# A change to a kernel

A Trainium2 kernel in raw Bass. Each change is traced through the code before it is run; then its result is given, and at the end why.

## The inputs

From the reference program:

~~~python
kernel_name = 'mk_audio_tower_d2_tok_aud1d256_r4_42f6e2'
~~~

The reference program's inputs, by name, type and shape:

~~~text
x: float32 [16, 4096]
L0_attn_Q: float32 [8, 32, 64]
L0_attn_K: float32 [8, 32, 64]
L0_attn_VO: float32 [8, 64, 64]
L0_ffn_gate_w: float32 [64, 16]
L0_ffn_gate_b: float32 [16]
L0_ffn_w1: float32 [16, 64, 128]
L0_ffn_b1: float32 [16, 128]
L0_ffn_w2: float32 [16, 128, 64]
L0_ffn_b2: float32 [16, 64]
L0_ffn_gamma: float32 [64]
L0_ffn_beta: float32 [64]
L1_attn_Wqk: float32 [128, 64]
L1_attn_Wv: float32 [64, 64]
L1_attn_Wpos: float32 [8, 3]
L1_attn_bpos: float32 [8]
L1_attn_Wproj: float32 [64, 64]
L1_attn_bproj: float32 [64]
L1_attn_gating: float32 [8]
L1_ffn_router_w: float32 [8, 64]
L1_ffn_w1: float32 [8, 64, 64]
L1_ffn_b1: float32 [8, 64]
L1_ffn_w2: float32 [8, 64, 64]
L1_ffn_b2: float32 [8, 64]
~~~

## The kernel

This version passes the check below. Parts that the changes do not touch are left out, as marked.

~~~python
from contextlib import ExitStack
import numpy as np
import concourse.bass as bass
from concourse import mybir
ALU = mybir.AluOpType
ACT = mybir.ActivationFunctionType
AX = mybir.AxisListType
F32 = mybir.dt.float32
F32R = mybir.dt.float32r
BF16 = mybir.dt.bfloat16
U32 = mybir.dt.uint32
P = 128
B, SIG = 16, 4096
UP = 4
WIN = 64
NW = 255
HOP = WIN // UP
# ... lines 18 to 20 left out
D = WIN
WALL = 16 * P + 4 * P
Q0, K0, V0 = 0, 256, 512
GATE, ROUTER = slice(0, 16), slice(16, 24)
# ... lines 25 to 27 left out
NT = 2 * B
H = 8
PAIRS = H // 2
UNITS = B * PAIRS
CH = 8
TC = NT // CH
# ... lines 34 to 39 left out
def bc(ap, shape):
    return ap.broadcast_to(shape)
def span(start, n):
    return slice(start, start + n) if isinstance(start, int) else bass.ds(start, n)
class Chain:
    def __init__(self, eng, sem):
        self.eng, self.sem, self.n, self.base = eng, sem, 0, 0
# ... lines 47 to 58 left out
def tower(nc, x, taps, consts, w_raw, gate_b0, w1_01, b1_0, w2_0, b2_0, gamma,
          split_sel, wpos, wproj, bproj, b1_1, w2_1, b2_1, out):
    with ExitStack() as ctx:
        def sb(name, shape, dt=F32):
            return ctx.enter_context(nc.sbuf_tensor(name, shape, dt))
        ps = ctx.enter_context(nc.psum_tensor("ps", [P, 8, 512], F32))
        res = sb("res", [P, NT, D])
# ... lines 66 to 68 left out
        columns = [xab[:, k, 0:B].rearrange("p b q -> p (b q)").rearrange("p (c q) -> p c q", c=CH) for k in range(2)]
        cst = sb("cst", [P, consts.shape[1]])
        ident_b = sb("ident_b", [P, P], BF16)
        fold = sb("fold", [P, D])
# ... lines 73 to 84 left out
        b1s = [sb("b1s0", [P, 16]), sb("b1s1", [P, 4])]
        w2s = [sb("w2s0", [P, 16, D]), sb("w2s1", [P, 4, D])]
        wall = sb("wall", [P, WALL])
# ... lines 88 to 95 stand in the diff
        column_rest = [big[:, 6144 + 512 * n:6144 + 512 * n + 512] for n in range(2)]
        o_id = 0
# ... lines 98 to 100 left out
        o_sel1 = o_dist + 2 * 256
        o_neg = o_sel1 + 4 * 2 * 64
        o_cmp = o_neg + 1
        ident = cst[:, o_id:o_id + P]
        cmp = cst[:, o_cmp:o_cmp + 4 * HS]
        dft = cst[:, o_dft:o_dft + P]
        iota = cst[:, o_iota:o_iota + 16]
# ... lines 108 to 110 left out
        def sem(name):
            held.append(nc.alloc_semaphore(name))
            return held[-1]
        def phase(program):
            program()
            nc.clear_and_free_semaphores(held)
            held.clear()
            nc.all_engine_barrier()
        def chain(eng, name):
            return Chain(eng, sem(name))
# ... lines 121 to 283 left out
                def _(pool):
                    link = chain(pool, "tok_pool")
                    nc.gpsimd.memset(wps[:], 0.0).then_inc(s_wz, 1)
                    link(nc.gpsimd.memset(xab[:, :, B], 0.0))
                    pool.wait_ge(s_cst, 16)
                    link(nc.gpsimd.tensor_copy(ident_b[:], ident))
                    link(nc.gpsimd.tensor_tensor(fold[:], ident[:, 0:D], ident[:, D:P], ALU.add))
                @block.tensor
                def _(pe):
                    def turn(g):
                        for c in range(4):
                            pair = z[:, g // 2, 8 * (g % 2) + 2 * c:8 * (g % 2) + 2 * c + 2].rearrange("p b j -> p (b j)")
                            last = nc.tensor.transpose(ps[:, g, P * c:P * c + P], pair, ident)
                        last.then_inc(s_tr, 1)
# ... lines 298 to 316 left out
                    sem(f"{tag}_{n}") for n in ("turned", "x_hi", "x_hi_again", "x_rest", "x_mid", "x_lo"))
            def turn(self, pe, c):
                if c >= 2:
                    pe.wait_ge(self.s_r, c - 1)
                for k in range(TC):
                    last = nc.tensor.transpose(ps[:, c % 2, P * k:P * k + P], x2[:, TC * c + k].rearrange("p a d -> p (a d)"), ident)
                last.then_inc(self.s_tr, 1)
# ... lines 324 to 343 left out
        class RowParts:
            RING = 4
# ... lines 346 to 371 left out
            def columns_out(self, dve, c):
                dve.wait_ge(self.s_tr, c + 1)
                for k in range(2):
                    nc.vector.tensor_copy(columns[k][:, c], self.turned[:, c % self.RING, k]).then_inc(self.s_col, 1)
        def attention_prep0():
# ... lines 377 to 388 left out
            with nc.Block() as block:
# ... lines 390 to 392 left out
                    def normed(c):
                        q = slice(TC * c, TC * c + TC)
                        nc.vector.tensor_tensor(xr[:, c], xc[:, q], bc(sd[:, q].unsqueeze(2), [P, TC, D]), ALU.mult).then_inc(s_x, 1)
# ... lines 396 to 429 left out
                def _(pe):
                    for c in range(CH):
                        rows.turn(pe, c)
# ... lines 433 to 451 stand in the diff
                        sp.dma_start(dst, src).then_inc(s_w, 16)
                        n += 16
                    sp.wait_ge(s_w, n)
# ... lines 455 to 487 left out
            def normed(self, out_, tiles, t):
                return nc.vector.tensor_scalar(out_, tiles, self.both[:, t, 0:1], self.rs[:, t:t + 1], ALU.subtract, ALU.mult)
            def scale_twice(self, dve, i, out_, tiles):
                dve.wait_ge(self.s_rs, i + 1)
                for t in range(self.n):
                    last = self.normed(out_[:, t], bc(tiles[:, t].unsqueeze(1), [P, 2, D]), t)
                self.link(last)
# ... lines 495 to 767 left out
                    def weigh(r, R):
                        pool.wait_ge(s_inv, R + 1)
                        nc.gpsimd.tensor_tensor(e_sb[r % 4], e_sb[r % 4], bc(inverse[r % 4].unsqueeze(3), [P, 2, 2, 256]), ALU.mult).then_inc(s_A, 1)
# ... lines 771 to 792 left out
        v1 = [mid[:, 512 * n:512 * n + 512].rearrange("p (c h s) -> p c h s", c=2, h=H) for n in range(2)]
        posv = mid[:, 1024:1024 + 2048].rearrange("p (t b d) -> p t b d", t=2, b=B)
# ... lines 795 to 1035 stand in the diff
            def take(n, dt=F32):
                a = big[:, pos[0]:pos[0] + n]
# ... lines 1038 to 1040 left out
            parts = [take(384, BF16).rearrange("p (s q) -> p s q", s=3) for _ in range(2)]
# ... lines 1042 to 1061 left out
            Y = ps[:, 6, 384:512].rearrange("p (t d) -> p t d", t=2)
# ... lines 1063 to 1066 left out
            s_st, s_q, s_k = (sem("L1_" + n) for n in ("stacked", "q_in_sbuf", "k_in_sbuf"))
            s_S, s_max, s_mhl, s_mtp, s_qm = (sem("L1_" + n) for n in ("scores", "max", "max_parts", "max_turned", "q_with_max"))
            s_T, s_E, s_v, s_PV, s_O = (sem("L1_" + n) for n in ("turned_scores", "exps", "values_padded", "outputs", "outputs_in_sbuf"))
            s_OT, s_otr, s_bl, s_oTp, s_oT, s_y, s_fin = (sem("L1_" + n) for n in (
                "outputs_turned", "turned_outputs_read", "blended", "blend_turned", "blend_in_sbuf", "projected", "added"))
# ... lines 1072 to 1077 stand in the diff
                return slice(64 * j, 64 * j + 64)
            with nc.Block() as block:
                @block.tensor
                def _(pe):
# ... lines 1082 to 1167 left out
                    pe.wait_ge(s_k, 1)
                    stack(0, 1)
                    scores(0)
                    for k in range(2 * PAIRS):
                        slot(0, k)
# ... lines 1173 to 1180 stand in the diff
                        act.wait_ge(s_st, U + 1)
                        if not isinstance(U, int) or U >= 4:
                            act.wait_ge(s_T, U - 3)
                        nc.scalar.activation(qs[k % 4], QS, ACT.Copy).then_inc(s_q, 1)
                        nc.scalar.activation(ks[k % 4], KS, ACT.Identity, bias=cst[:, o_neg:o_neg + 1]).then_inc(s_k, 1)
                    def high(b, par):
                        act.wait_ge(s_qkp, b + 1)
                        if not isinstance(b, int) or b >= 2:
                            act.wait_ge(s_st, PAIRS * (b - 1))
                        nc.scalar.activation(parts[par][:, 0], QK, ACT.Copy).then_inc(s_hi, 1)
                    def slot(j, k, do=("unit", "exp", "o")):
# ... lines 1192 to 1210 left out
                        if p == 2 and (not known or b >= 2):
# ... lines 1212 to 1214 left out
                            nc.scalar.activation(oT_sb, BT, ACT.Copy).then_inc(s_oT, 1)
# ... lines 1216 to 1218 left out
                    for j in range(2):
                        for k in range(2 * PAIRS):
                            slot(j, k)
# ... lines 1222 to 1229 stand in the diff
                    def remains(b, par):
                        dve.wait_ge(s_hi, b + 1)
                        if not isinstance(b, int) or b >= 2:
                            dve.wait_ge(s_parts, b - 1)
                        nc.vector.tensor_tensor(rest[par], QK, parts[par][:, 0], ALU.subtract).then_inc(s_rest, 1)
                    def maxima(U, k):
                        dve.wait_ge(s_S, U + 1)
                        nc.vector.tensor_reduce(mx[k % 2], S[:, :, :, 0:NW], AX.X, ALU.max).then_inc(s_max, 1)
                    def max_parts(U, k):
                        dve.wait_ge(s_max, U + 1)
                        if not isinstance(U, int) or U >= 2:
                            dve.wait_ge(s_mtp, U - 1)
                        m = mhl[k % 2].rearrange("p t (j c) -> p t j c", j=2)[:, :, :, ROWS:ROWS + 2]
# ... lines 1243 to 1248 stand in the diff
                        par, p = at(k)
                        b = 2 * j + par
                        if "unit" in do:
# ... lines 1252 to 1255 left out
                            nc.vector.tensor_tensor(qm[k % 2], qs[k % 4], MT, ALU.add).then_inc(s_qm, 1)
                            max_parts(U + 1, k + 1)
                        if p == 0 and "unit" in do:
                            remains(b + 1, (par + 1) % 2)
                        if p == 1 and (not known or b >= 3):
# ... lines 1261 to 1267 stand in the diff
                            link(nc.vector.tensor_tensor(rgate, rinv, omg, ALU.mult))
                            if not known or b >= 2:
                                dve.wait_ge(s_oTp, b - 1)
                            nc.vector.tensor_tensor(blend.rearrange("p t (h d) -> p t h d", h=H), by_head[:, :, :, 0:HS - 1],
                                                    bc(rgate.unsqueeze(3), [P, 2, H, D // H]), ALU.mult).then_inc(s_otr, 1)
                        if p == 3 and (not known or b >= 2):
                            dve.wait_ge(s_y, b - 1)
                            rs = res[:, span(2 * (b - 2), 2)]
                            nc.vector.tensor_tensor(rs, rs, Y, ALU.add).then_inc(s_fin, 1)
                            dve.wait_ge(s_fin, b - 1)
                    for n in range(2):
                        nc.vector.memset(mhl[n], 0.0).then_inc(s_zero, 1)
                    nc.vector.memset(zero, 0.0).then_inc(s_zero, 1)
                    dve.wait_ge(s_zero, 2)
                    norm.start()
                    remains(0, 0)
                    maxima(0, 0)
                    max_parts(0, 0)
# ... lines 1286 to 1295 stand in the diff
                    def fetch(b, par):
                        if not isinstance(b, int) or b >= 2:
                            pool.wait_ge(s_qkp, b - 1)
                        nc.gpsimd.tensor_copy(xs[par], xab[:, :, b]).then_inc(s_xs, 1)
                    def split(b, par):
                        pool.wait_ge(s_rest, b + 1)
                        if not isinstance(b, int) or b >= 2:
                            pool.wait_ge(s_st, PAIRS * (b - 1))
                        nc.gpsimd.tensor_tensor(parts[par][:, 1], rest[par], bc(zero, [P, 256]), ALU.add).then_inc(s_md, 1)
# ... lines 1305 to 1315 left out
                    def slots(b, par):
# ... lines 1317 to 1323 left out
                        if not known or b + 3 <= B:
# ... lines 1325 to 1330 stand in the diff
                    split(0, 0)
                    pad(0, 0)
                    fetch(2, 0)
                    pool.wait_ge(norm.s_nh, 1)
# ... lines 1335 to 1341 left out
                    norm.root(pool, B - 3)
# ... lines 1343 to 1348 stand in the diff
            RING = 4
# ... lines 1350 to 1357 left out
            ct = [take(512) for _ in range(2)]
            hid = [[take(512) for _ in range(2)] for _ in range(2)]
# ... lines 1360 to 1362 left out
            yy = take(TC * D).rearrange("p (t d) -> p t d", t=TC)
            lg, comb, pick = (take(TC * E).rearrange("p (t e) -> p t e", t=TC) for _ in range(3))
            v8 = take(8 * TC).rearrange("p (t e) -> p t e", t=TC)
            i8 = take(8 * TC).bitcast(U32).rearrange("p (t e) -> p t e", t=TC)
            idx = take(2 * TC).rearrange("p (t e) -> p t e", t=TC)
            wts = take(4 * TC).rearrange("p (e t) -> p e t", e=4)
# ... lines 1369 to 1395 left out
                    def logits(c, q):
                        pe.wait_ge(s_xc, c + 1)
                        if not isinstance(c, int) or c >= 1:
                            pe.wait_ge(s_ct, c)
                        for k in range(TC):
                            last = nc.tensor.matmul(R[:, E * k:E * k + E], xc[q][0:D, P * k:P * k + P], gates[0:D, GATE], start=True, stop=True)
                        last.then_inc(s_lg, 1)
                    def weights(c):
                        pe.wait_ge(s_comb, c + 1)
                        if not isinstance(c, int) or c >= 2:
                            pe.wait_ge(s_tot, c - 1)
                        for k in range(TC):
                            last = nc.tensor.transpose(R[0:E, P * k:P * k + P], comb[:, k], ident)
                        last.then_inc(s_ctp, 1)
# ... lines 1410 to 1465 left out
                    def columns_out(c, q):
                        act.wait_ge(s_tr, c + 1)
                        if not isinstance(c, int) or c >= 2:
                            act.wait_ge(s_h, DUOS * (c - 1))
                        nc.scalar.activation(xc[q], X, ACT.Copy).then_inc(s_xc, 1)
                    def gap(c):
                        act.wait_ge(s_dv, c + 1)
                        nc.scalar.activation(wts[:, 0], wts[:, 0], ACT.Exp).then_inc(s_ex, 1)
                    def weights(c, q):
                        act.wait_ge(s_ctp, c + 1)
                        if not isinstance(c, int) or c >= 2:
                            act.wait_ge(s_cd, 16 * (c - 1))
                        nc.scalar.activation(ct[q][0:E], R[0:E], ACT.Copy).then_inc(s_ct, 1)
# ... lines 1479 to 1555 left out
                        def spread():
                            link(times(comb, 0))
                            link(times(pick, 1))
                            nc.vector.tensor_tensor(comb, comb, pick, ALU.add).then_inc(s_comb, 1)
# ... lines 1560 to 1698 left out
        def attention_prep1():
# ... lines 1700 to 1708 left out
            with nc.Block() as block:
# ... lines 1710 to 1768 left out
                def _(dve):
# ... lines 1770 to 1793 left out
                    for h in range(H):
                        dve.wait_ge(s_pvt, h + 1)
                        shape = [P, 2, B, D // H]
# ... lines 1797 to 1808 left out
        phase(tokens)
        phase(attention_prep0)
# ... lines 1811 to 1819 stand in the diff
    pos = (np.arange(n, dtype=f) / f(n - 1)) * f(SIG - 1)
    i0 = np.floor(pos)
# ... lines 1822 to 1838 left out
    ident = np.eye(P, dtype=f)
# ... lines 1840 to 1844 left out
    iota = np.tile(np.arange(16), (P, 1))
# ... lines 1846 to 1869 left out
def kernel(**inputs):
# ... lines 1871 to 1880 left out
    feeds = {
# ... lines 1882 to 1887 left out
        "split_sel": stack_table(), "wpos": wpos,
# ... lines 1889 to 1895 stand in the diff
    for name, v in feeds.items():
# ... lines 1897 to 1903 left out
~~~

## The check

Each version is built for the chip and then run in the instruction-level simulator with its race detector on. The run must end, and the outputs must be finite and agree with the reference within bounds. A version can fail by a data race, a semaphore race, a deadlock, NaN or inf, wrong values, a read of memory that it has not written, or a refusal by the build. The simulator fills memory that was never written with NaN and refuses most reads of bytes that still belong to an earlier tile.

## Change 1, to the kernel above

~~~diff
--- before.py
+++ after.py
@@ -88,8 +88,8 @@
         wst = [wall[:, 0:16 * P], wall[:, 16 * P:WALL]]
         gates = sb("gates", [P, 24])
         b2s = sb("b2s", [P, 8])
-        b2p = sb("b2p", [P, 3, D], BF16)
-        selb = sb("selb", [P, 8, P], BF16)
+        b2p = sb("b2p", [3 * 32, D], BF16)
+        selb = sb("selb", [3 * 8, 4, P], BF16)
         big = sb("big", [P, 8 * 2048])
         mid = sb("mid", [P, 6 * 1024])
         x2 = big[:, 11264:15872].rearrange("p (t a d) -> p t a d", t=NT + TC, a=2)
@@ -433,19 +433,21 @@
                 @block.gpsimd
                 def _(pool):
                     link = chain(pool, "a0_pool")
-                    link(nc.gpsimd.memset(b2p[:], 0.0))
                     pool.wait_ge(s_b2, 16)
-                    raw_b, rest_b = (mid[0:24, 4096 + D * n:4096 + D * n + D] for n in range(2))
-                    hi, md, lo = (b2p[0:24, n] for n in range(3))
+                    raw_b, rest_b = (mid[0:96, 4096 + D * n:4096 + D * n + D] for n in range(2))
+                    hi, md = (mid[0:96, 4224 + D * n // 2:4224 + D * n // 2 + D // 2].bitcast(BF16) for n in range(2))
                     link(nc.gpsimd.tensor_copy(hi, raw_b))
                     link(nc.gpsimd.tensor_tensor(rest_b, raw_b, hi, ALU.subtract))
                     link(nc.gpsimd.tensor_copy(md, rest_b))
-                    link(nc.gpsimd.tensor_tensor(lo, rest_b, md, ALU.subtract))
+                    link(nc.gpsimd.tensor_copy(b2p[0:32], raw_b[0:32]))
+                    link(nc.gpsimd.tensor_copy(b2p[32:64], rest_b[32:64]))
+                    link(nc.gpsimd.tensor_tensor(b2p[64:96], rest_b[64:96], md[64:96], ALU.subtract))
+                    link(nc.gpsimd.tensor_copy(selb[0:24].rearrange("p e f -> p (e f)"), cst[0:24, o_sel1:o_sel1 + 4 * P]))
                     for c in range(CH):
                         rows.low(pool, c)
                 @block.sync
                 def _(sp):
-                    sp.dma_start(mid[0:24, 4096:4096 + D], b2_1).then_inc(s_b2, 16)
+                    sp.dma_start(mid[0:96, 4096:4096 + D], b2_1).then_inc(s_b2, 16)
                     sp.wait_ge(s_b2, 16)
                     n = 0
                     for dst, src in ((w2s[0][:], w2_0), (w2s[1][:], w2_1), (bprojb[:], bproj), (gb[:], gamma_beta), (b2s[:], b2_0), (wall[:], w1_01)):
@@ -795,241 +797,8 @@
         omg = mid[:, 5120:5136].rearrange("p (t h) -> p t h", t=2)
         xcol = big[:, 0:4096].rearrange("p (c q) -> p c q", c=CH)
         ct = big[:, 4096:6144].bitcast(BF16).rearrange("p (c q) -> p c q", c=CH)
-        mo = big[:, 6144:16384]
-        def experts_prep1():
-            E = 8
-            E3 = 3 * E
-            t = "m1_"
-            lg = mo[:, 1024:1024 + NT * E].rearrange("p (t e) -> p t e", t=NT)
-            v8 = mo[:, 1536:1792].rearrange("p (t e) -> p t e", t=NT)
-            i8 = mo[:, 1792:2048].bitcast(U32).rearrange("p (t e) -> p t e", t=NT)
-            idx = mo[:, 2048:2112].rearrange("p (t e) -> p t e", t=NT)
-            wts = mo[:, 2112:2112 + 4 * NT].rearrange("p (e t) -> p e t", e=4)
-            comb = mo[:, 2304:2304 + NT * E].rearrange("p (t e) -> p t e", t=NT)
-            pick = mo[:, 2816:2816 + NT * E].rearrange("p (t e) -> p t e", t=NT)
-            c3 = mo[:, 3328:3328 + NT * 3 * E // 2].bitcast(BF16).rearrange("p (t s e) -> p t s e", t=NT, s=3)
-            s_lg, s_lc = sem(t + "logits"), sem(t + "logits_out")
-            s_dv, s_ex, s_c3, s_ctp, s_ct, s_zero = (sem(t + n) for n in ("gap", "gap_exp", "parts", "weights_turned", "weights_ready", "weights_zeroed"))
-            s_tr, s_xc = sem(t + "turned"), sem(t + "columns")
-            half = NT // 2
-            with nc.Block() as block:
-                @block.tensor
-                def _(pe):
-                    for c in range(CH + 3):
-                        if c < CH:
-                            if c >= 2:
-                                pe.wait_ge(s_xc, c - 1)
-                            for k in range(TC):
-                                last = nc.tensor.transpose(ps[:, c % 2, P * k:P * k + P], x2[:, TC * c + k].rearrange("p a d -> p (a d)"), ident)
-                            last.then_inc(s_tr, 1)
-                        if c >= 3:
-                            d = c - 3
-                            pe.wait_ge(s_xc, d + 1)
-                            if d >= 2:
-                                pe.wait_ge(s_lc, d - 1)
-                            for k in range(TC):
-                                last = nc.tensor.matmul(ps[:, 2 + d % 2, E * k:E * k + E], xcol[0:D, d, P * k:P * k + P], gates[0:D, ROUTER], start=True, stop=True)
-                            last.then_inc(s_lg, 1)
-                    for c in range(CH):
-                        pe.wait_ge(s_c3, 2 * c // CH + 1)
-                        if c >= 2:
-                            pe.wait_ge(s_ct, c - 1)
-                        bank = ps[0:E3, 6 + c % 2, 0:256].bitcast(BF16)
-                        for k in range(TC):
-                            last = nc.tensor.transpose(bank[:, P * k:P * k + P], c3[:, TC * c + k].rearrange("p s e -> p (s e)"), ident_b[:])
-                        last.then_inc(s_ctp, 1)
-                @block.scalar
-                def _(act):
-                    def gap(n):
-                        act.wait_ge(s_dv, n + 1)
-                        s = slice(half * n, half * n + half)
-                        nc.scalar.activation(wts[:, 0, s], wts[:, 0, s], ACT.Exp).then_inc(s_ex, 1)
-                    def weights(c):
-                        act.wait_ge(s_ctp, c + 1)
-                        act.wait_ge(s_zero, 1)
-                        nc.scalar.activation(ct[0:E3, c], ps[0:E3, 6 + c % 2, 0:256].bitcast(BF16), ACT.Copy).then_inc(s_ct, 1)
-                    for c in range(CH):
-                        act.wait_ge(s_tr, c + 1)
-                        nc.scalar.activation(xcol[:, c], ps[:, c % 2], ACT.Copy).then_inc(s_xc, 1)
-                    for n in range(2):
-                        gap(n)
-                    for c in range(CH):
-                        weights(c)
-                @block.vector
-                def _(dve):
-                    link = chain(dve, t + "dve")
-                    def best(c):
-                        dve.wait_ge(s_lg, c + 1)
-                        tl = slice(TC * c, TC * c + TC)
-                        lp = ps[:, 2 + c % 2, 0:TC * E].rearrange("p (t e) -> p t e", t=TC)
-                        nc.vector.tensor_copy(lg[:, tl], lp).then_inc(s_lc, 1)
-                        dve.wait_ge(s_lc, c + 1)
-                        for n in range(TC * c, TC * c + TC):
-                            last = nc.vector.max(v8[:, n], lg[:, n])
-                        link(last)
-                        for n in range(TC * c, TC * c + TC):
-                            last = nc.vector.max_index(i8[:, n], v8[:, n], lg[:, n])
-                        link(last)
-                    def difference(n):
-                        s = slice(half * n, half * n + half)
-                        nc.vector.tensor_tensor(wts[:, 0, s], v8[:, s, 1], v8[:, s, 0], ALU.subtract).then_inc(s_dv, 1)
-                        link(nc.vector.tensor_copy(idx[:, s], i8[:, s, 0:2]))
-                    def combine(n):
-                        s = slice(half * n, half * n + half)
-                        shape = [P, half, E]
-                        where = lambda dst, i: nc.vector.tensor_tensor(dst[:, s], bc(iota[:, 0:E].unsqueeze(1), shape), bc(idx[:, s, i].unsqueeze(2), shape), ALU.is_equal)
-                        link(where(comb, 0))
-                        link(where(pick, 1))
-                        dve.wait_ge(s_ex, n + 1)
-                        link(nc.vector.tensor_scalar(wts[:, 1, s], wts[:, 0, s], 1.0, None, ALU.add))
-                        link(nc.vector.reciprocal(wts[:, 2, s], wts[:, 1, s]))
-                        link(nc.vector.tensor_tensor(wts[:, 3, s], wts[:, 0, s], wts[:, 2, s], ALU.mult))
-                        for i, dst in ((0, comb), (1, pick)):
-                            link(nc.vector.tensor_tensor(dst[:, s], dst[:, s], bc(wts[:, 2 + i, s].unsqueeze(2), shape), ALU.mult))
-                        link(nc.vector.tensor_tensor(comb[:, s], comb[:, s], pick[:, s], ALU.add))
-                        link(nc.vector.tensor_copy(c3[:, s, 0], comb[:, s]))
-                        link(nc.vector.tensor_tensor(pick[:, s], comb[:, s], c3[:, s, 0], ALU.subtract))
-                        link(nc.vector.tensor_copy(c3[:, s, 1], pick[:, s]))
-                        nc.vector.tensor_tensor(c3[:, s, 2], pick[:, s], c3[:, s, 1], ALU.subtract).then_inc(s_c3, 1)
-                    for c in range(CH + 3):
-                        if c >= 3:
-                            best(c - 3)
-                        if c == 3 + CH // 2 - 1:
-                            difference(0)
-                    difference(1)
-                    combine(0)
-                    combine(1)
-                @block.gpsimd
-                def _(pool):
-                    link = chain(pool, t + "pool")
-                    nc.gpsimd.memset(ct, 0.0).then_inc(s_zero, 1)
-                    pool.wait_ge(s_zero, 1)
-                    link(nc.gpsimd.memset(selb[:], 0.0))
-                    link(nc.gpsimd.tensor_copy(selb[0:E3, 0:4].rearrange("p e f -> p (e f)"), cst[0:E3, o_sel1:o_sel1 + 4 * P]))
-        def experts1():
-            NS = 4
-            GROUPS = NS // 2
-            t = "e1_"
-            hid = [mo[:, 512 * n:512 * n + 512] for n in range(4)]
-            wgt = [mo[:, 2048 + 512 * n:2560 + 512 * n] for n in range(4)]
-            y_sb = mo[:, 4096:4608]
-            yy = mo[:, 4608:4864].rearrange("p (t d) -> p t d", t=TC)
-            s_h, s_hid, s_cb, s_wgt, s_w2 = (sem(t + n) for n in ("hidden", "activated", "weights_spread", "weighted", "second_done"))
-            s_ysb, s_yt, s_fin, s_out = (sem(t + n) for n in ("sum_in_sbuf", "sum_turned", "added", "stored"))
-            H1, CB, Y, YT = (lambda g, n: ps[:, 2 * g + n]), (lambda n: ps[:, 4 + n]), ps[:, 6], ps[:, 7]
-            link = chain(nc.vector, t + "dve")
-            with nc.Block() as block:
-                @block.tensor
-                def _(pe):
-                    def hidden(c, g, s):
-                        if not isinstance(s, int) or s >= 2:
-                            pe.wait_ge(s_hid, s - 1)
-                        for n in range(2):
-                            half = slice(D * n, D * n + D)
-                            last = nc.tensor.matmul(H1(g, n), wst[1][half, P * (2 * g + n):P * (2 * g + n) + P], xcol[half, c], start=True, stop=True)
-                        last.then_inc(s_h, 1)
-                    def spread(c, g, s):
-                        if not isinstance(s, int) or s >= 1:
-                            pe.wait_ge(s_wgt, s)
-                        for n in range(2):
-                            last = nc.tensor.matmul(CB(n), selb[:, 2 * g + n], ct[:, c], start=True, stop=True)
-                        last.then_inc(s_cb, 1)
-                    def second(c, g, s):
-                        if g == 0 and (not isinstance(c, int) or c >= 1):
-                            pe.wait_ge(s_ysb, c)
-                        pe.wait_ge(s_wgt, s + 1)
-                        for n in range(2):
-                            last = nc.tensor.matmul(Y[D * n:D * n + D], w2s[1][:, 2 * g + n], wgt[2 * g + n], start=(g == 0), stop=(g == GROUPS - 1))
-                        if g == 0:
-                            for n in range(3):
-                                last = nc.tensor.matmul(Y[0:D], b2p[:, n], ct[:, c], start=False, stop=False)
-                        last.then_inc(s_w2, 1)
-                    def turn(c):
-                        pe.wait_ge(s_ysb, c + 1)
-                        if not isinstance(c, int) or c >= 1:
-                            pe.wait_ge(s_fin, c)
-                        for k in range(TC):
-                            last = nc.tensor.matmul(YT[:, D * k:D * k + D], y_sb[:, P * k:P * k + P], fold[:], start=True, stop=True)
-                        last.then_inc(s_yt, 1)
-                    def chunk(c, end):
-                        known = isinstance(c, int)
-                        s = GROUPS * c
-                        hidden(c, 1, s + 1)
-                        spread(c, 0, s)
-                        if not known or c >= 1:
-                            second(c - 1, 1, s - 1)
-                        if not end:
-                            hidden(c + 1, 0, s + 2)
-                        spread(c, 1, s + 1)
-                        if not known or c >= 1:
-                            turn(c - 1)
-                        second(c, 0, s)
-                    hidden(0, 0, 0)
-                    for c in range(CH):
-                        chunk(c, c == CH - 1)
-                    second(CH - 1, 1, GROUPS * CH - 1)
-                    turn(CH - 1)
-                @block.scalar
-                def _(act):
-                    def y_out(c):
-                        act.wait_ge(s_w2, GROUPS * (c + 1))
-                        if not isinstance(c, int) or c >= 1:
-                            act.wait_ge(s_yt, c)
-                        nc.scalar.activation(y_sb, Y, ACT.Copy).then_inc(s_ysb, 1)
-                    def chunk(c):
-                        known = isinstance(c, int)
-                        for g in range(GROUPS):
-                            s = GROUPS * c + g
-                            act.wait_ge(s_h, s + 1)
-                            if not known or s >= 2:
-                                act.wait_ge(s_wgt, s - 1)
-                            for n in range(2):
-                                last = nc.scalar.activation(hid[2 * g + n], H1(g, n), ACT.Gelu, bias=b1s[1][:, 2 * g + n:2 * g + n + 1])
-                            last.then_inc(s_hid, 1)
-                            if g == 0 and (not known or c >= 1):
-                                y_out(c - 1)
-                    chunk(0)
-                    with act.Fori(1, CH) as c:
-                        chunk(c)
-                    y_out(CH - 1)
-                @block.vector
-                def _(dve):
-                    link.eng = dve
-                    def finish(c):
-                        y = YT[:, 0:TC * D].rearrange("p (t d) -> p t d", t=TC)
-                        tl = span(TC * c, TC)
-                        dve.wait_ge(s_yt, c + 1)
-                        link(nc.vector.tensor_tensor(yy, y, x2[:, tl, 0], ALU.add))
-                        nc.vector.tensor_tensor(res[:, tl], res[:, tl], yy, ALU.add).then_inc(s_fin, 1)
-                    def chunk(c):
-                        known = isinstance(c, int)
-                        for g in range(GROUPS):
-                            s = GROUPS * c + g
-                            dve.wait_ge(s_hid, s + 1)
-                            dve.wait_ge(s_cb, s + 1)
-                            if not known or s >= 2:
-                                dve.wait_ge(s_w2, s - 1)
-                            for n in range(2):
-                                last = nc.vector.tensor_tensor(wgt[2 * g + n], hid[2 * g + n], CB(n), ALU.mult)
-                            last.then_inc(s_wgt, 1)
-                            if g == 1 and (not known or c >= 1):
-                                finish(c - 1)
-                    chunk(0)
-                    link.loop(chunk, 1, CH, 1)
-                    finish(CH - 1)
-                @block.sync
-                def _(sp):
-                    def store(c):
-                        sp.wait_ge(s_fin, c + 1)
-                        for tq in range(2):
-                            for first, n in ((0, 112), (112, 16 - tq)):
-                                src = res[first:first + n].rearrange("p (b t) d -> p b t d", t=2)
-                                sp.dma_start(out[bass.ds(2 * c, 2), P * tq + first:P * tq + first + n].rearrange("b w d -> w b d"),
-                                             src[:, bass.ds(2 * c, 2), tq]).then_inc(s_out, 16)
-                    with sp.Fori(0, CH) as c:
-                        store(c)
-                    sp.wait_ge(s_out, 16 * 4 * CH)
-        def attention1():
+        mo = big[:, 6144:11264]
+        def attention1_and_experts1():
             scale = (D // H) ** -0.5
             QUADS = 2
             pos = [0]
@@ -1072,6 +841,28 @@
             s_zero = sem("L1_max_zeroed")
             link = chain(nc.vector, "L1_dve")
             norm = TileNorm("L1", link, take(64), 2)
+            s_nx = sem("L1_next_normed")
+            E = 8
+            PART = 3 * E
+            half = NT // 2
+            c3 = mid[:, 3072:3072 + NT * 48].bitcast(BF16).rearrange("p (t r s) -> p t r s", t=NT, r=3)
+            small_work = lambda first, n: mid[:, first:first + n * NT].rearrange("p (t e) -> p t e", t=NT)
+            lg, comb = small_work(4608, E), small_work(4864, E)
+            v8, pick = small_work(5136, E), small_work(5392, E)
+            i8, idx = small_work(5648, E).bitcast(U32), small_work(5904, 2)
+            wts = mid[:, 5968:5968 + 4 * NT].rearrange("p (e t) -> p e t", e=4)
+            hid = [mo[:, 512 * n:512 * n + 512] for n in range(4)]
+            wgt = [mo[:, 2048 + 512 * n:2560 + 512 * n] for n in range(4)]
+            y_sb = mo[:, 4096:4608]
+            yy = mo[:, 4608:4864].rearrange("p (t d) -> p t d", t=TC)
+            GROUPS = 2
+            LOGIT_BANK, WEIGHT_BANK = (2, 3, 5, 7), (4, 6, 4, 5)
+            H1, CB, Y1, YT = (lambda g, n: ps[:, 2 * g + n]), (lambda n: ps[:, 4 + n]), ps[:, 6], ps[:, 7]
+            turned_weights = lambda d: ps[0:96, WEIGHT_BANK[d // 2], 256 * (d % 2):256 * (d % 2) + 256].bitcast(BF16)
+            s_tr, s_xc, s_lg, s_lc, s_dv, s_ex = (sem("e1_" + n) for n in ("x_turned", "x_columns", "logits", "logits_out", "gap", "gap_exp"))
+            s_c3, s_ctp, s_ct, s_pad3 = (sem("e1_" + n) for n in ("weight_parts", "weights_turned", "weights_ready", "weight_parts_zeroed"))
+            s_h, s_hid, s_cb, s_wgt, s_w2 = (sem("e1_" + n) for n in ("hidden", "activated", "weights_spread", "weighted", "second_done"))
+            s_ysb, s_yt, s_done, s_out = (sem("e1_" + n) for n in ("sum_in_sbuf", "sum_turned", "added", "stored"))
             def at(k):
                 return (k // PAIRS) % 2, k % PAIRS
             def head(j):
@@ -1173,8 +964,115 @@
                     with pe.Fori(1, B // 2) as j:
                         for k in range(2 * PAIRS):
                             slot(j, k)
-                    for k in range(2 * PAIRS):
-                        slot(B // 2, k, (("turned", "tail"), ("pv", "tail"))[k] if k < 2 else ("tail",))
+                    slot(B // 2, 0, ("turned", "tail"))
+                    slot(B // 2, 1, ("pv", "tail"))
+                    def x_turn(c):
+                        pe.wait_ge(s_nx, 2 * c + 2)
+                        if c < 2:
+                            pe.wait_ge(s_max, UNITS)
+                        else:
+                            pe.wait_ge(s_xc, c - 1)
+                        for k in range(TC):
+                            last = nc.tensor.transpose(ps[:, c % 2, P * k:P * k + P], x2[:, TC * c + k].rearrange("p a d -> p (a d)"), ident)
+                        last.then_inc(s_tr, 1)
+                    def logits(c):
+                        pe.wait_ge(s_xc, c + 1)
+                        if c < 2:
+                            pe.wait_ge(s_E, UNITS)
+                        elif c == 2:
+                            pe.wait_ge(s_k, UNITS)
+                        elif c == 3:
+                            pe.wait_ge(s_qm, UNITS)
+                        else:
+                            pe.wait_ge(s_lc, c - 3)
+                        for k in range(TC):
+                            last = nc.tensor.matmul(ps[:, LOGIT_BANK[c % 4], E * k:E * k + E], xcol[0:D, c, P * k:P * k + P], gates[0:D, ROUTER], start=True, stop=True)
+                        last.then_inc(s_lg, 1)
+                    def weights(d):
+                        pe.wait_ge(s_c3, d // 4 + 1)
+                        for k in range(TC):
+                            last = nc.tensor.transpose(turned_weights(d)[:, P * k:P * k + P], c3[:, TC * d + k].rearrange("p r s -> p (r s)"), ident_b[:])
+                        last.then_inc(s_ctp, 1)
+                    def hidden(c, g):
+                        s = GROUPS * c + g
+                        if s == 0:
+                            pe.wait_ge(s_xc, CH)
+                        elif s == 1:
+                            pe.wait_ge(s_lc, CH - 2)
+                        else:
+                            pe.wait_ge(s_hid, s - 1)
+                        for n in range(2):
+                            h = slice(D * n, D * n + D)
+                            last = nc.tensor.matmul(H1(g, n), wst[1][h, P * (2 * g + n):P * (2 * g + n) + P], xcol[h, c], start=True, stop=True)
+                        last.then_inc(s_h, 1)
+                    def spread(c, g):
+                        s = GROUPS * c + g
+                        pe.wait_ge(s_ct, 4 if s < 5 else CH)
+                        pe.wait_ge(s_lc, CH)
+                        if s >= 1:
+                            pe.wait_ge(s_wgt, s)
+                        for n in range(2):
+                            last = nc.tensor.matmul(CB(n), selb[:, 2 * g + n], ct[0:PART, c], start=True, stop=True)
+                        last.then_inc(s_cb, 1)
+                    def second(c, g):
+                        s = GROUPS * c + g
+                        if g == 0 and c >= 1:
+                            pe.wait_ge(s_ysb, c)
+                        pe.wait_ge(s_wgt, s + 1)
+                        for n in range(2):
+                            last = nc.tensor.matmul(Y1[D * n:D * n + D], w2s[1][:, 2 * g + n], wgt[2 * g + n], start=(g == 0), stop=(g == GROUPS - 1))
+                        if g == 0:
+                            last = nc.tensor.matmul(Y1[0:D], b2p[:], ct[0:96, c], start=False, stop=False)
+                        last.then_inc(s_w2, 1)
+                    def sum_turn(c):
+                        pe.wait_ge(s_ysb, c + 1)
+                        if c >= 1:
+                            pe.wait_ge(s_done, c)
+                        for k in range(TC):
+                            last = nc.tensor.matmul(YT[:, D * k:D * k + D], y_sb[:, P * k:P * k + P], fold[:], start=True, stop=True)
+                        last.then_inc(s_yt, 1)
+                    x_turn(0)
+                    x_turn(1)
+                    slot(B // 2, 2, ("tail",))
+                    logits(0)
+                    x_turn(2)
+                    slot(B // 2, 3, ("tail",))
+                    logits(1)
+                    x_turn(3)
+                    logits(2)
+                    x_turn(4)
+                    logits(3)
+                    x_turn(5)
+                    slot(B // 2, 6, ("tail",))
+                    logits(4)
+                    slot(B // 2, 7, ("tail",))
+                    x_turn(6)
+                    logits(5)
+                    x_turn(7)
+                    logits(6)
+                    logits(7)
+                    hidden(0, 0)
+                    pe.wait_ge(s_O, QUADS * B)
+                    pe.wait_ge(s_fin, B)
+                    for d in range(4):
+                        weights(d)
+                    for c in range(CH):
+                        hidden(c, 1)
+                        spread(c, 0)
+                        if c >= 1:
+                            second(c - 1, 1)
+                        if c == 2:
+                            pe.wait_ge(s_wgt, GROUPS * c + 1)
+                            for d in range(4, CH):
+                                weights(d)
+                        if c < CH - 1:
+                            hidden(c + 1, 0)
+                        spread(c, 1)
+                        if c >= 1:
+                            sum_turn(c - 1)
+                        second(c, 0)
+                    second(CH - 1, 1)
+                    sum_turn(CH - 1)
                 @block.scalar
                 def _(act):
                     def stack_out(U, k):
@@ -1222,8 +1120,48 @@
                     with act.Fori(2, B // 2) as j:
                         for k in range(2 * PAIRS):
                             slot(j, k)
-                    for k in range(2 * PAIRS):
-                        slot(B // 2, k, ("exp", "o") if k == 0 else ("o",) if k < PAIRS else ())
+                    slot(B // 2, 0, ("exp", "o"))
+                    def columns_out(c):
+                        act.wait_ge(s_tr, c + 1)
+                        nc.scalar.activation(xcol[:, c], ps[:, c % 2], ACT.Copy).then_inc(s_xc, 1)
+                    def gap(n):
+                        act.wait_ge(s_dv, n + 1)
+                        tl = slice(half * n, half * n + half)
+                        nc.scalar.activation(wts[:, 0, tl], wts[:, 0, tl], ACT.Exp).then_inc(s_ex, 1)
+                    def weights(d):
+                        act.wait_ge(s_ctp, d // 2 * 2 + 2)
+                        nc.scalar.activation(ct[0:96, d], turned_weights(d), ACT.Copy).then_inc(s_ct, 1)
+                    def y_out(c):
+                        act.wait_ge(s_w2, GROUPS * (c + 1))
+                        if c >= 1:
+                            act.wait_ge(s_yt, c)
+                        nc.scalar.activation(y_sb, Y1, ACT.Copy).then_inc(s_ysb, 1)
+                    columns_out(0)
+                    slot(B // 2, 2, ("o",))
+                    for c in range(1, 6):
+                        columns_out(c)
+                    slot(B // 2, 6, ())
+                    gap(0)
+                    for c in range(6, CH):
+                        columns_out(c)
+                    for d in range(4):
+                        weights(d)
+                    gap(1)
+                    for c in range(CH):
+                        for g in range(GROUPS):
+                            s = GROUPS * c + g
+                            act.wait_ge(s_h, s + 1)
+                            if s >= 2:
+                                act.wait_ge(s_wgt, s - 1)
+                            for n in range(2):
+                                last = nc.scalar.activation(hid[2 * g + n], H1(g, n), ACT.Gelu, bias=b1s[1][:, 2 * g + n:2 * g + n + 1])
+                            last.then_inc(s_hid, 1)
+                            if g == 0 and c >= 1:
+                                y_out(c - 1)
+                            if g == 0 and c == 2:
+                                for d in range(4, CH):
+                                    weights(d)
+                    y_out(CH - 1)
                 @block.vector
                 def _(dve):
                     link.eng = dve
@@ -1243,6 +1181,12 @@
                         mt = mx[k % 2].rearrange("p j t -> p t j")
                         link(nc.vector.tensor_copy(m[:, :, :, 0], mt))
                         nc.vector.tensor_tensor(m[:, :, :, 1], mt, m[:, :, :, 0], ALU.subtract).then_inc(s_mhl, 1)
+                    def scale_twice(b):
+                        dve.wait_ge(norm.s_rs, b + 1)
+                        for t in range(2):
+                            last = norm.normed(x2[:, span(2 * b, 2)][:, t], bc(res[:, span(2 * b, 2)][:, t].unsqueeze(1), [P, 2, D]), t)
+                        last.then_inc(s_nx, 1)
+                        dve.wait_ge(s_nx, b + 1)
                     def slot(j, k, do=("unit",)):
                         U = 2 * PAIRS * j + k
                         known = isinstance(j, int)
@@ -1261,7 +1205,7 @@
                             norm.stats(res[:, span(2 * (b - 3), 2)])
                             norm.variance()
                         if p == 2 and (not known or b >= 3):
-                            norm.scale_twice(dve, b - 3, x2[:, span(2 * (b - 3), 2)], res[:, span(2 * (b - 3), 2)])
+                            scale_twice(b - 3)
                         if p == 3 and (not known or 1 <= b <= B):
                             dve.wait_ge(s_OT, b)
                             link(nc.vector.reciprocal(rinv, by_head[:, :, :, HS - 1]))
@@ -1286,10 +1230,85 @@
                     for j in range(2):
                         for k in range(2 * PAIRS):
                             slot(j, k)
-                    per = 2 * (4 + 2 + 1 + 2)
+                    per = 2 * (4 + 2 + 2)
                     link.loop(lambda j: [slot(j, k) for k in range(2 * PAIRS)], 2, B // 2, per)
-                    for k in range(2 * PAIRS + 3):
-                        slot(B // 2 + k // 8, k % 8, ())
+                    def best(c):
+                        dve.wait_ge(s_lg, c + 1)
+                        tl = slice(TC * c, TC * c + TC)
+                        lp = ps[:, LOGIT_BANK[c % 4], 0:TC * E].rearrange("p (t e) -> p t e", t=TC)
+                        nc.vector.tensor_copy(lg[:, tl], lp).then_inc(s_lc, 1)
+                        dve.wait_ge(s_lc, c + 1)
+                        for n in range(TC * c, TC * c + TC):
+                            last = nc.vector.max(v8[:, n], lg[:, n])
+                        link(last)
+                        for n in range(TC * c, TC * c + TC):
+                            last = nc.vector.max_index(i8[:, n], v8[:, n], lg[:, n])
+                        link(last)
+                    def difference(n):
+                        tl = slice(half * n, half * n + half)
+                        nc.vector.tensor_tensor(wts[:, 0, tl], v8[:, tl, 1], v8[:, tl, 0], ALU.subtract).then_inc(s_dv, 1)
+                        link(nc.vector.tensor_copy(idx[:, tl], i8[:, tl, 0:2]))
+                    def combine(n):
+                        tl = slice(half * n, half * n + half)
+                        shape = [P, half, E]
+                        where = lambda dst, i: nc.vector.tensor_tensor(dst[:, tl], bc(iota[:, 0:E].unsqueeze(1), shape), bc(idx[:, tl, i].unsqueeze(2), shape), ALU.is_equal)
+                        link(where(comb, 0))
+                        link(where(pick, 1))
+                        dve.wait_ge(s_ex, n + 1)
+                        link(nc.vector.tensor_scalar(wts[:, 1, tl], wts[:, 0, tl], 1.0, None, ALU.add))
+                        link(nc.vector.reciprocal(wts[:, 2, tl], wts[:, 1, tl]))
+                        link(nc.vector.tensor_tensor(wts[:, 3, tl], wts[:, 0, tl], wts[:, 2, tl], ALU.mult))
+                        for i, dst in ((0, comb), (1, pick)):
+                            link(nc.vector.tensor_tensor(dst[:, tl], dst[:, tl], bc(wts[:, 2 + i, tl].unsqueeze(2), shape), ALU.mult))
+                        link(nc.vector.tensor_tensor(comb[:, tl], comb[:, tl], pick[:, tl], ALU.add))
+                        thrice = lambda a: bc(a[:, tl].unsqueeze(2), [P, half, 3, E])
+                        hi, md, lo = (c3[:, tl, :, E * n:E * n + E] for n in range(3))
+                        if n == 0:
+                            dve.wait_ge(s_pad3, 1)
+                        link(nc.vector.tensor_copy(hi, thrice(comb)))
+                        link(nc.vector.tensor_tensor(pick[:, tl], comb[:, tl], hi[:, :, 0], ALU.subtract))
+                        link(nc.vector.tensor_copy(md, thrice(pick)))
+                        nc.vector.tensor_tensor(lo, thrice(pick), md, ALU.subtract).then_inc(s_c3, 1)
+                    def finish(c):
+                        y = YT[:, 0:TC * D].rearrange("p (t d) -> p t d", t=TC)
+                        tl = slice(TC * c, TC * c + TC)
+                        dve.wait_ge(s_yt, c + 1)
+                        link(nc.vector.tensor_tensor(yy, y, x2[:, tl, 0], ALU.add))
+                        nc.vector.tensor_tensor(res[:, tl], res[:, tl], yy, ALU.add).then_inc(s_done, 1)
+                    def weigh(c, g):
+                        s = GROUPS * c + g
+                        dve.wait_ge(s_hid, s + 1)
+                        dve.wait_ge(s_cb, s + 1)
+                        if s >= 2:
+                            dve.wait_ge(s_w2, s - 1)
+                        for n in range(2):
+                            last = nc.vector.tensor_tensor(wgt[2 * g + n], hid[2 * g + n], CB(n), ALU.mult)
+                        last.then_inc(s_wgt, 1)
+                    slot(B // 2, 1, ())
+                    best(0)
+                    slot(B // 2, 2, ())
+                    best(1)
+                    slot(B // 2, 3, ())
+                    best(2)
+                    slot(B // 2, 5, ())
+                    best(3)
+                    difference(0)
+                    slot(B // 2, 6, ())
+                    slot(B // 2, 7, ())
+                    slot(B // 2 + 1, 1, ())
+                    combine(0)
+                    slot(B // 2 + 1, 2, ())
+                    for c in range(4, CH):
+                        best(c)
+                    difference(1)
+                    for c in range(CH):
+                        weigh(c, 0)
+                        weigh(c, 1)
+                        if c == 0:
+                            combine(1)
+                        else:
+                            finish(c - 1)
+                    finish(CH - 1)
                 @block.gpsimd
                 def _(pool):
                     link_p = chain(pool, "L1_pool")
@@ -1325,6 +1344,7 @@
                             fetch(b + 3, 1 - par)
                         if not known or b >= 1:
                             add_pos(b - 1)
+                    nc.gpsimd.memset(c3, 0.0).then_inc(s_pad3, 1)
                     for b in range(2):
                         fetch(b, b)
                     pool.wait_ge(s_zero, 3)
@@ -1343,6 +1363,18 @@
                     add_pos(B - 1)
                     norm.root(pool, B - 2)
                     norm.root(pool, B - 1)
+                @block.sync
+                def _(sp):
+                    def store(c):
+                        sp.wait_ge(s_done, c + 1)
+                        for tq in range(2):
+                            for first, n in ((0, 112), (112, 16 - tq)):
+                                src = res[first:first + n].rearrange("p (b t) d -> p b t d", t=2)
+                                sp.dma_start(out[bass.ds(2 * c, 2), P * tq + first:P * tq + first + n].rearrange("b w d -> w b d"),
+                                             src[:, bass.ds(2 * c, 2), tq]).then_inc(s_out, 16)
+                    with sp.Fori(0, CH) as c:
+                        store(c)
+                    sp.wait_ge(s_out, 16 * 4 * CH)
         def experts0():
             E = 16
             DUOS = E // 2
@@ -1811,9 +1843,7 @@
         phase(attention0)
         phase(experts0)
         phase(attention_prep1)
-        phase(attention1)
-        phase(experts_prep1)
-        phase(experts1)
+        phase(attention1_and_experts1)
 def tap_table():
     f = np.float32
     n = (SIG - 1) * UP + 1
@@ -1889,7 +1919,7 @@
         "wproj": a["L1_attn_Wproj"].T, "bproj": a["L1_attn_bproj"][None],
         "b1_1": a["L1_ffn_b1"].reshape(4, P).T,
         "w2_1": a["L1_ffn_w2"].reshape(4, P, D).transpose(1, 0, 2),
-        "b2_1": np.concatenate([a["L1_ffn_b2"]] * 3),
+        "b2_1": np.tile(np.concatenate([a["L1_ffn_b2"]] * 3 + [np.zeros((8, D), np.float32)]), (3, 1)),
     }
     nc = _bacc.Bacc("TRN2", target_bir_lowering=False, num_devices=1)
     arrays, args = {}, []
~~~

### Trace

1. The diff, in order.
- Buffers: `b2p` becomes [96, 64] BF16 and `selb` [24, 4, 128] BF16.
- `attention_prep0` pool and sync: `b2_1` loads 96 rows into `mid[0:96, 4096:4160]`. Bias parts go to `b2p`, and `selb` is filled from `cst`.
- The bodies of `experts_prep1` and `experts1` go; `mo` shrinks to `big[:, 6144:11264]`.
- The merged function adds `c3`, `lg`, `comb`, `v8`, `pick`, `i8`, `idx`, `wts` in `mid`, and new semaphores.
- PE, ACT, DVE and pool tails are rewritten, a sync store is added, and `per` changes from 18 to 16.
- The phase list shrinks, and the host tiles `b2_1`.

2. Bias parts. The host stacks 3·8+8 = 32 rows three times: 96×64, equal to the DMA target. `raw_b` is 4096:4160, `rest_b` 4160:4224, `hi` 4224:4256 and `md` 4256:4288 in fp32 words; each bitcast gives 64 BF16. Row groups 0:32, 32:64 and 64:96 get hi, middle and low, each op reading and writing the same partitions, with `link` after each. All 96 rows of `b2p` are written. Whether prep0 keeps something else at `mid` 4224:4288 is in left-out lines.

3. `selb`. `cst[0:24, o_sel1:o_sel1 + 4 * P]` has 512 columns, the gap up to `o_neg` (4·2·64 = 512). The shape fits [24, 4·128]. PE reads `selb[:, 2*g+n]` with `ct[0:24, c]`, so K = 24 on both sides.

4. `mid` layout. `c3` is 32·48 = 1536 words, 3072:4608, viewed as (32, 3, 32) BF16. `lg` is 4608:4864, `comb` 4864:5120, `omg` keeps 5120:5136, `v8` 5136:5392, `pick` to 5648, `i8` to 5904, `idx` to 5968, `wts` to 6096, under 6144. No overlap with `posv` (ends 3072). The pad columns 24:32 come from `nc.gpsimd.memset(c3, 0.0).then_inc(s_pad3, 1)`, awaited in `combine(0)`. The transposed 96 rows thus match `b2p`: each of three copies holds hi, md, lo, zeros. All nine products are summed, as before.

5. `big` overlap. `xcol` is 0:4096, `ct` 4096:6144, and `mo` reaches 6144+4864 = 11008, below `x2` at 11264. These share space with `take` buffers. `columns_out(0)` waits on `s_tr`, incremented after PE's `slot(B // 2, 1, ("pv", "tail"))`. The Trainium skill's TensorE page says matmuls complete in program order, so the PE reads of `parts`, `qs`, `ks` and exps are over. Still live are, among others, outputs, `blend`, `oT_sb` and norm scratch; their offsets are left out, so whether they lie above 4096 cannot be read here. For `ct` and `mo`, PE passes `x_turn(7)` (`s_nx` 16, norm over) and `pe.wait_ge(s_fin, B)` before `weights(0)`; ACT's first gelu follows `weights(0..3)`. That part closes.

6. Is `s_max >= UNITS` enough for banks 0 and 1? `max_parts(U + 1, k + 1)` runs at U = 63 and waits for 65, so a dummy unit 64 exists and its maxima also read S. Suspicion: `x_turn(0)` overwrites S under `maxima(64)`. No line stands between the `qm` op and `max_parts`, so `maxima(64)` must precede `qm(63)` on DVE. The turned scores of unit 63, in PE `slot(B // 2, 0, ...)`, need the max from `s_qm` 64. That wait is among left-out lines, but the DVE queue is strict FIFO, so `s_qm` 64 follows the read. This closes on that dependence.

7. DVE tail. Old slots were (8,0) to (9,2). With `do=()`, p = 0 does nothing, so dropping (8,0), (8,4) and (9,0) loses nothing. Stats 13, 14, 15 run in (8,1), (8,5), (9,1); scales in (8,2), (8,6), (9,2); adds 14 and 15 in (8,3), (8,7). After the loop `s_nx` is 13, then 14, 15, 16. `scale_twice` no longer uses `link`, hence one less per b: 4+2+2 per b agrees with `per`. Its wait on `s_nx` replaces the link.

8. PE and ACT skipped slots. PE drops tails 4 and 5; ACT drops 1, 3, 4, 5 and 7. ACT copies BT at p = 2, keeping (8,2) and (8,6). The last pair of PVs ends at PE slot 1, so the last "o" fits ACT slot 2; `QUADS * B` = 32 means two per b, at even p. DVE needs `s_OT` 16 and `s_y` 15 in (8,3), served by PE slot 3. Exact PE tail bodies are left out.

9. Deadlock trace.
- `x_turn(0)` and `x_turn(1)` need `s_nx` 4 at most.
- ACT `columns_out(0)` then runs slot (8,2); PE slot 2, `logits(0)`, `x_turn(2)` (`s_xc` 1), slot 3, `logits(1)` follow.
- DVE `best(1)` precedes its (8,3), and PE reaches `logits(1)` without needing blend 15, which only slot 6 turns.
- `logits(3)` feeds `best(3)`, then `difference(0)`, then `gap(0)`. ACT reaches `gap(0)` after `columns_out(5)` and slot (8,6); `x_turn(5)` needs `s_nx` 12, already there.
- `x_turn(7)` needs 16, after `combine(0)`, which needs `s_ex` 1. No cycle.

10. Logit banks (2, 3, 5, 7). `logits(4)` to `(7)` wait `s_lc` 1 to 4, the same-bank predecessor each time. `hidden(0, 1)` on banks 2 and 3 waits `s_lc` 6, covering chunks 4 and 5. `spread` waits `s_lc` 8, covering bank 5; bank 7's first `sum_turn` comes later.

11. Weight banks (4, 6, 4, 5). ACT waits `d // 2 * 2 + 2`, so both transposes of a bank are done before a read, as the PSUM collision rule on the Trainium skill's PSUM page demands. `spread(0, 0)` waits `s_ct` 4, freeing bank 4; `second(0, 0)` into bank 6 waits `s_wgt` 1, which follows it. At c = 2 PE waits `s_wgt` 5, so CB of s = 4 has been read, then turns d = 4..7. `spread` at s = 5 waits `s_ct` 8. ACT copies them after gelu s = 4 and `y_out(1)`; `y_out(1)` needs `s_w2` 4, from `second(1, 1)`, issued before the wait. `combine(1)` runs after `weigh(0, 1)`, so `s_c3` 2 arrives.

12. Steady and last trips. `second(c, 0)` waits `s_ysb` c; `y_out(c-1)` follows gelu (c, 0), whose `hidden` was issued in trip c-1. `finish(c-1)` follows `weigh(c, 1)`. At the end `second(7, 1)` gives `s_w2` 16, `y_out(7)`, `sum_turn(7)`, `finish(7)`. The bias uses `start=False` after the group opener in the same quadrants, so it adds. The store waits `s_done` c+1, and `s_out` ends at 16·4·8 as issued.

13. Operands: the turned bank is [96, 512] BF16 by even unit-step runs, legal for a 2-byte transpose. `hi` and `thrice` are [P, 16, 3, 8], three free dimensions like the `blend` op. Pool touches only SBUF.

14. No printed line fails. The riskiest access is `xcol` written over attention scratch while the tail runs; PE order before `s_tr` closes it for the PE reads of `parts`, `qs`, `ks` and exps, and the offsets of the small tail buffers are unseen. A race there is the main residual risk. The forecast is a pass.

Verdict before the run: it passes the check (chance of passing: 73 in 100).

### Result

The version passed the check. It also gave the right result on a Trainium2 chip.

## Why change 1 passed

A near version failed with a data race:

~~~text
PsumBankConflict: PSUM bank conflict (core 0): Activation READ(ps) and the earlier PE WRITE(ps) both use PSUM bank 4, partitions 0-31, and nothing orders them: the earlier instruction is PE instruction #3533 and engine Activation is only synchronized with PE instructions through #3529.
Prior Instruction I-6046 :  PE Matmult out=[dt.bfloat16@ps_set+4992:[[8192, 96], [1, 128]]] in=[dt.bfloat16@ident_b_set:[[128, 128], [1, 128]], dt.bfloat16@mid_set+6816:[[12288, 128], [1, 96]]] start_tensor_calc=True stop_tensor_calc=True is_transpose=True tile_size=(128, 128) tile_position=(0, 0)  update:S[e1_weights_turned]++1
[cut]
~~~

From that version to this one:

~~~diff
--- before.py
+++ after.py
@@ -1130,5 +1130,5 @@
                         nc.scalar.activation(wts[:, 0, tl], wts[:, 0, tl], ACT.Exp).then_inc(s_ex, 1)
                     def weights(d):
-                        act.wait_ge(s_ctp, d + 1)
+                        act.wait_ge(s_ctp, d // 2 * 2 + 2)
                         nc.scalar.activation(ct[0:96, d], turned_weights(d), ACT.Copy).then_inc(s_ct, 1)
                     def y_out(c):
~~~

It holds because ACT reads a shared PSUM bank only after PE has finished both halves of it. `turned_weights` places two chunks in each bank: `WEIGHT_BANK[d // 2]` with columns `256 * (d % 2)`. PE issues `weights(0)` to `weights(3)` back to back, with no wait on ACT between them. The protection is `act.wait_ge(s_ctp, d // 2 * 2 + 2)`: chunks 0 and 1 wait for 2, chunks 2 and 3 for 4.

The near version had `d + 1`. Its message names the PE write at `ps_set+4992`. In BF16 elements, bank 4 starts at 4096, chunk 1 at 4608, and its transpose k = 3 at 4992. The source `mid_set+6816` is (6816 − 6144) / 96 = tile 7, again d = 1, k = 3. ACT was synchronized only through #3529; the four transposes of chunk 1 end at #3533. So the reader was likely the copy in `weights(0)`, released at count 1.

The rule comes from the message and from the Trainium skill's PSUM page: two engines may not touch one bank and 32-partition quadrant at once, even at disjoint columns. Reuse is guarded too: `spread` waits on `s_ct`, and before `weights(4)` PE waits on `s_wgt` 5.

The trace in hindsight. Step 11 decided it: it found the two-chunk wait and tied it to the bank collision rule, the fault the near version shows. One count there is false: "both transposes of a bank" should be eight, two chunks of `TC` = 4; the conclusion stands. Step 14 ranked the `xcol` overlay as riskiest; the near run points to the bank sharing closed in step 11. Two smaller statements are also wrong, without effect on the forecast. Step 1 says the pool tail is rewritten, but the diff only puts a memset of `c3` ahead of the first `fetch`. Step 13 calls the [96, 512] BF16 view a bank, but it is half of one.

Steps 2, 5, 6 and 8 rested partly on left-out lines: prep0's use of `mid` 4224:4288, the `take` offsets, the placing of `maxima(64)`, and the PE tail bodies. The pass settles that the simulator found no race, deadlock or wrong value there. The chip run gave the right result once, which does not by itself prove those orders.

To carry over. When a change packs two chunks into one PSUM bank, check that the reader on another engine waits for the last write to that bank and not only for its own columns.
